# Regrouping of the adjacency stream into five-row groups with a new ring, PSUM and tail layout, and buffer reuse for the output

A Trainium2 kernel in raw Bass, reviewed for correctness before it was run.

## The reference

~~~python
import numpy as np
import jax
import jax.numpy as jnp
def _softmax(x, axis=-1):
    return jax.nn.softmax(x, axis=axis)
def _gelu(x):
    return jax.nn.gelu(x, approximate=True)
def _silu(x):
    return jax.nn.silu(x)
def _sigmoid(x):
    return jax.nn.sigmoid(x)
def _layernorm(x, axis=-1, eps=1e-05):
    m = jnp.mean(x, axis=axis, keepdims=True)
    v = jnp.var(x, axis=axis, keepdims=True)
    return (x - m) / jnp.sqrt(v + eps)
def _scatter_add(tgt, idx, src, axis=0):
    return tgt.at[idx].add(src)
def _segment_sum(src, seg, n):
    return jax.ops.segment_sum(src, seg, n)
kernel_name = 'mk_adj_resnorm_d1_adj_r2_46d33d'
def setup_inputs(seed: int=0):
    np.random.seed(seed)
    _w = jnp.asarray
    def _rec_inputs():
        import jax
        import jax.numpy as jnp
        _gk = jax.random.key(seed)
        x = -0.000929 + 1 * jax.random.normal(jax.random.fold_in(_gk, 1), (8192, 64), jnp.float32)
        _a = jax.random.bernoulli(jax.random.fold_in(_gk, 2), 0.000488281, (8192, 8192))
        _a = jnp.logical_or(_a, jnp.swapaxes(_a, -1, -2))
        _a = jnp.logical_or(_a, jnp.eye(8192, dtype=bool))
        _af = _a.astype(jnp.float32)
        _af = _af * jax.random.uniform(jax.random.fold_in(_gk, 3), (8192, 8192), jnp.float32, 0.05, 1)
        adj = _af
        return (x, adj)
    x, adj = _rec_inputs()
    def _L0_gnn_setup():
        import jax, jax.numpy as jnp
        import numpy as np
        P_DROP = 0.1
        key = jax.random.key(seed)
        k1, k2, k3 = jax.random.split(key, 3)
        N, D = (8192, 64)
        x = jax.random.normal(k1, (N, D), dtype=jnp.float32)
        adj = jax.random.uniform(k2, (N, N), dtype=jnp.float32)
        u = jax.random.uniform(k3, (N, D), dtype=jnp.float32)
        return {'x': x, 'adj': adj, 'u': u}
    _L0_gnn_all = _L0_gnn_setup()
    _L0_gnn_in = {k: v for k, v in _L0_gnn_all.items() if k in ('u',)}
    del _L0_gnn_all
    return {'x': x, 'adj': adj, 'L0_gnn_u': _L0_gnn_in['u']}
def reference(x, adj, L0_gnn_u):
    import jax
    import jax.numpy as jnp
    def _L0_gnn_ref(x, adj, u):
        import jax, jax.numpy as jnp
        import numpy as np
        P_DROP = 0.1
        keep = (u >= P_DROP).astype(x.dtype)
        x_drop = x * keep / (1.0 - P_DROP)
        return jnp.matmul(adj, x_drop)
    x = _layernorm(x + _L0_gnn_ref(x, adj, L0_gnn_u), axis=-1)
    return x
_drawn_inputs = setup_inputs
def setup_inputs(seed=0):
    import zlib
    import numpy as np
    out = dict(_drawn_inputs(seed))
    spreads = {}
    factors = {}
    for name, (base, spread) in spreads.items():
        noise = np.random.default_rng([zlib.crc32(name.encode()), seed]).standard_normal(out[name].shape)
        drawn = base * np.exp(spread * noise) if base else spread * noise
        out[name] = jnp.asarray(drawn.astype(out[name].dtype))
    for name, factor in factors.items():
        out[name] = (out[name] * factor).astype(out[name].dtype)
    return out
~~~

## The kernel before

This version passed the check below.

~~~python
import concourse.bass as bass
from concourse import mybir
from contextlib import ExitStack
N = 8192
D = 64
P = 128
KT = N // P
P_DROP = 0.1
EPS = 1e-5
R = 8
FULL = 7
SLOT = 8192
SLOTS = 4
NC = KT * R * P // SLOT
MAIN = FULL * NC
RING = SLOTS * SLOT
TAIL = [(4, [8] * 8), (2, [16, 16, 8, 8, 8, 8]), (1, [16] * 4), (1, [16, 16, 8, 8, 6, 4, 3, 2, 1])]
FIRST_ROW = [FULL * R + sum(rows for rows, _ in TAIL[:n]) for n in range(len(TAIL))]
FIRST_PIECE = [sum(len(tiles) for _, tiles in TAIL[:n]) for n in range(len(TAIL))]
WIDE = TAIL[0][1][0] * TAIL[0][0] * P
X_PARTS = 4
PART = KT * D // X_PARTS
PT = KT // X_PARTS
HALF = R * P // 2
assert FULL * R + sum(rows for rows, _ in TAIL) == KT
assert all(sum(tiles) == KT for _, tiles in TAIL)
assert MAIN % SLOTS == 0 and len(TAIL[0][1]) * WIDE == RING
def pieces(n):
    rows, tiles = TAIL[n]
    at = sum(TAIL[m][0] for m in range(n)) * KT * P
    out = []
    for i, count in enumerate(tiles):
        before = sum(tiles[:i])
        out.append((before, count, at + before * rows * P, count * rows * P, (at + before * rows * P) % RING))
    return out
def build(nc: bass.Bass, x: bass.AP, adj: bass.AP, u: bass.AP, out: bass.AP):
    fp32 = mybir.dt.float32
    ALU = mybir.AluOpType
    ACT = mybir.ActivationFunctionType
    x_rows = x.rearrange("(p t) d -> p (t d)", p=P)
    u_rows = u.rearrange("(p t) d -> p (t d)", p=P)
    out_rows = out.rearrange("(p t) d -> p (t d)", p=P)
    adj_main = adj[0:MAIN * P * SLOT].rearrange("(n p c) -> n p c", p=P, c=SLOT)
    def tail_block(start, width):
        first = (MAIN * SLOT + start) * P
        return adj[first:first + width * P].rearrange("(p c) -> p c", p=P)
    with ExitStack() as ctx:
        def sb(name, shape):
            return ctx.enter_context(nc.sbuf_tensor(name, shape, fp32))
        def sem(name):
            return ctx.enter_context(nc.semaphore(name))
        def ps(name, cols):
            return ctx.enter_context(nc.psum_tensor(name, [P, cols], fp32))
        adj_ring = sb("adj_ring", [P, RING])
        x_nat = sb("x_nat", [P, KT * D])
        u_nat = sb("u_nat", [P, KT * D])
        normed = u_nat
        x_drop = sb("x_drop", [P, KT * D])
        identity = sb("identity", [P, P])
        twofold = sb("twofold", [P, D])
        eps = sb("eps", [P, 1])
        acc_sb = sb("acc_sb", [P, HALF])
        summed = sb("summed", [P, R * D])
        stats = sb("stats", [P, R, 6])
        gap = sb("gap", [P, R])
        within = sb("within", [P, R])
        between = sb("between", [P, R])
        squares = sb("squares", [P, R])
        twice_mean = sb("twice_mean", [P, R])
        mean = sb("mean", [P, R])
        std = sb("std", [P, R])
        rstd = sb("rstd", [P, R])
        mean_var = sb("mean_var", [P, 2])
        acc = ps("acc", HALF)
        tail_acc = [ps(f"tail_acc{n}", max(rows, 2) * P // 2) for n, (rows, _) in enumerate(TAIL[:3])]
        last_acc = tail_acc[0]
        back = [ps(f"back{b}", HALF) for b in range(2)]
        final = ps("final", D)
        chunk_loaded = [sem(f"chunk_loaded{s}") for s in range(SLOTS)]
        piece_loaded = [[sem(f"piece_loaded{n}_{i}") for i in range(len(tiles))]
                        for n, (_, tiles) in enumerate(TAIL)]
        adj_used = sem("adj_used")
        x_loaded = sem("x_loaded")
        kept_ready = sem("kept_ready")
        drop_ready = sem("drop_ready")
        zeros_ready = sem("zeros_ready")
        identity_ready = sem("identity_ready")
        twofold_ready = sem("twofold_ready")
        acc_copied = sem("acc_copied")
        back_ready = sem("back_ready")
        sum_ready = sem("sum_ready")
        stats_ready = sem("stats_ready")
        gap_ready = sem("gap_ready")
        parts_ready = sem("parts_ready")
        between_ready = sem("between_ready")
        squares_ready = sem("squares_ready")
        eps_ready = sem("eps_ready")
        std_ready = sem("std_ready")
        rstd_ready = sem("rstd_ready")
        normed_ready = sem("normed_ready")
        final_ready = sem("final_ready")
        final_stats = sem("final_stats")
        final_var = sem("final_var")
        out_stored = sem("out_stored")
        LAST = len(TAIL) - 1
        block = ctx.enter_context(nc.Block())
        @block.sync
        def _(sp):
            for s in range(SLOTS):
                sp.dma_start(adj_ring[:, s * SLOT:(s + 1) * SLOT], adj_main[s]).then_inc(chunk_loaded[s], 16)
            with sp.Fori(1, MAIN // SLOTS) as turn:
                for s in range(SLOTS):
                    sp.wait_ge(adj_used, (turn - 1) * SLOTS + s + 1)
                    sp.dma_start(adj_ring[:, s * SLOT:(s + 1) * SLOT],
                                 adj_main[turn * SLOTS + s]).then_inc(chunk_loaded[s], 16)
            for i, (_, _, start, width, at) in enumerate(pieces(0)):
                sp.wait_ge(adj_used, MAIN - SLOTS + at // SLOT + 1)
                sp.dma_start(adj_ring[:, at:at + width], tail_block(start, width)).then_inc(piece_loaded[0][i], 16)
            for n in range(1, len(TAIL)):
                for i, (_, _, start, width, at) in enumerate(pieces(n)):
                    sp.wait_ge(adj_used, MAIN + (at + width - 1) // WIDE + 1)
                    sp.dma_start(adj_ring[:, at:at + width], tail_block(start, width)).then_inc(piece_loaded[n][i], 16)
        @block.gpsimd
        def _(pool):
            nc.gpsimd.memset(eps[:], EPS).then_inc(eps_ready, 1)
            nc.gpsimd.memset(identity[:], 0.0).then_inc(zeros_ready, 1)
            pool.wait_ge(zeros_ready, 1)
            nc.gpsimd.affine_select(out=identity[:], in_=identity[:], compare_op=ALU.not_equal, fill=1.0,
                                    base=0, pattern=[[-1, P]], channel_multiplier=1).then_inc(identity_ready, 1)
            pool.wait_ge(identity_ready, 1)
            nc.gpsimd.tensor_tensor(twofold[:], identity[:, 0:D], identity[:, D:P], ALU.add).then_inc(twofold_ready, 1)
        @block.scalar
        def _(act):
            def root(n, rows):
                act.wait_ge(squares_ready, n + 1)
                nc.scalar.activation(std[:, 0:rows], squares[:, 0:rows], ACT.Sqrt, scale=1.0 / D,
                                     bias=eps[:]).then_inc(std_ready, 1)
            def store(n, row, rows):
                act.wait_ge(normed_ready, n + 1)
                act.dma_start(out_rows[:, bass.ds(row * D, rows * D)],
                              normed[:, bass.ds(row * D, rows * D)]).then_inc(out_stored, 16)
            act.dma_start(x_nat[:], x_rows).then_inc(x_loaded, 16)
            act.dma_start(u_nat[:], u_rows).then_inc(x_loaded, 16)
            act.wait_ge(eps_ready, 1)
            with act.Fori(0, FULL) as g:
                root(g, R)
                store(g, g * R, R)
            for n in range(LAST):
                root(FULL + n, TAIL[n][0])
                store(FULL + n, FIRST_ROW[n], TAIL[n][0])
            act.wait_ge(final_var, 1)
            nc.scalar.activation(std[:, 0:1], mean_var[:, 1:2], ACT.Sqrt, bias=eps[:]).then_inc(std_ready, 1)
            store(FULL + LAST, FIRST_ROW[LAST], 1)
            act.wait_ge(out_stored, 16 * (FULL + len(TAIL)))
        @block.tensor
        def _(pe):
            def product(into, rows, at, t):
                width = rows * P // 2
                for h in range(2):
                    last = nc.tensor.matmul(into[h * D:(h + 1) * D, 0:width], x_drop[:, t * D:(t + 1) * D],
                                            adj_ring[:, at + h * width:at + (h + 1) * width],
                                            start=(t == 0), stop=(t == KT - 1))
                return last
            def product_of_one(into, at, t):
                h = t % 2
                return nc.tensor.matmul(into[h * D:(h + 1) * D, 0:P], x_drop[:, t * D:(t + 1) * D],
                                        adj_ring[:, at:at + P], start=(t < 2), stop=(t >= KT - 2))
            def turn_back(rows, parts, done):
                for b in range(parts):
                    pe.wait_ge(acc_copied, done + b + 1)
                    for c in range(rows // 2 // parts):
                        at = (b * (rows // 2 // parts) + c) * P
                        last = nc.tensor.transpose(back[b][:, c * P:(c + 1) * P], acc_sb[:, at:at + P], identity[:])
                    last.then_inc(back_ready, 1)
            pe.wait_ge(identity_ready, 1)
            with pe.Fori(0, FULL) as g:
                tiles = SLOT // (R * P)
                for k in range(NC):
                    if k * tiles % PT == 0:
                        pe.wait_ge(drop_ready, k * tiles // PT + 1)
                    s = k % SLOTS
                    pe.wait_ge(chunk_loaded[s], (g * (NC // SLOTS) + k // SLOTS + 1) * 16)
                    for tt in range(tiles):
                        last = product(acc, R, s * SLOT + tt * R * P, k * tiles + tt)
                    last.then_inc(adj_used, 1)
                turn_back(R, 2, g * 2)
            for n, (rows, _) in enumerate(TAIL):
                into = tail_acc[n] if n < LAST else last_acc
                for i, (before, count, _, _, at) in enumerate(pieces(n)):
                    pe.wait_ge(piece_loaded[n][i], 16)
                    for tt in range(count):
                        if rows > 1:
                            last = product(into, rows, at + tt * rows * P, before + tt)
                        else:
                            last = product_of_one(into, at + tt * P, before + tt)
                    last.then_inc(adj_used, 1)
                    if i == 0 and n in (1, 2):
                        turn_back(TAIL[n - 1][0], 1, 2 * FULL + n - 1)
                    if i == 0 and n == 3:
                        pe.wait_ge(acc_copied, 2 * FULL + 3)
                        pe.wait_ge(twofold_ready, 1)
                        nc.tensor.matmul(back[0][:, 0:D], acc_sb[:, 0:P], twofold[:],
                                         start=True, stop=True).then_inc(back_ready, 1)
                    if i == 1 and n == 3:
                        row = FIRST_ROW[LAST]
                        nc.tensor.matmul(final[:], identity[:], x_nat[:, row * D:(row + 1) * D], start=True, stop=False)
            pe.wait_ge(acc_copied, 2 * FULL + 4)
            nc.tensor.matmul(final[:], acc_sb[:, 0:P], twofold[:], start=False, stop=True).then_inc(final_ready, 1)
        @block.vector
        def _(dve):
            def take(into, rows, used, parts):
                dve.wait_ge(adj_used, used)
                width = max(rows, 2) * P // 2 // parts
                for b in range(parts):
                    nc.vector.tensor_copy(acc_sb[:, b * width:(b + 1) * width],
                                          into[:, b * width:(b + 1) * width]).then_inc(acc_copied, 1)
            def normalise(n, row, rows, parts, done):
                width = rows * D // parts
                for b in range(parts):
                    dve.wait_ge(back_ready, done + b + 1)
                    nc.vector.tensor_tensor(summed[:, b * width:(b + 1) * width], back[b][:, 0:width],
                                            x_nat[:, bass.ds(row * D + b * width, width)],
                                            ALU.add).then_inc(sum_ready, 1)
                for r in range(rows):
                    if r % (rows // parts) == 0:
                        dve.wait_ge(sum_ready, done + r * parts // rows + 1)
                    last = nc.vector.bn_stats(stats[:, r, :], summed[:, r * D:(r + 1) * D])
                last.then_inc(stats_ready, 1)
                m0, q0, m1, q1 = (stats[:, 0:rows, i] for i in (1, 2, 4, 5))
                dve.wait_ge(stats_ready, n + 1)
                nc.vector.tensor_tensor(gap[:, 0:rows], m0, m1, ALU.subtract).then_inc(gap_ready, 1)
                nc.vector.tensor_tensor(within[:, 0:rows], q0, q1, ALU.add)
                nc.vector.tensor_tensor(twice_mean[:, 0:rows], m0, m1, ALU.add).then_inc(parts_ready, 1)
                dve.wait_ge(gap_ready, n + 1)
                nc.vector.scalar_tensor_tensor(out=between[:, 0:rows], in0=gap[:, 0:rows], scalar=D / 4,
                                               in1=gap[:, 0:rows], op0=ALU.mult, op1=ALU.mult
                                               ).then_inc(between_ready, 1)
                dve.wait_ge(parts_ready, n + 1)
                nc.vector.tensor_scalar(mean[:, 0:rows], twice_mean[:, 0:rows], 0.5, None, ALU.mult)
                dve.wait_ge(between_ready, n + 1)
                nc.vector.tensor_tensor(squares[:, 0:rows], within[:, 0:rows], between[:, 0:rows],
                                        ALU.add).then_inc(squares_ready, 1)
                dve.wait_ge(std_ready, n + 1)
                nc.vector.reciprocal(rstd[:, 0:rows], std[:, 0:rows]).then_inc(rstd_ready, 1)
                dve.wait_ge(rstd_ready, n + 1)
                for r in range(rows):
                    last = nc.vector.tensor_scalar(normed[:, bass.ds((row + r) * D, D)], summed[:, r * D:(r + 1) * D],
                                                   mean[:, r:r + 1], rstd[:, r:r + 1],
                                                   ALU.subtract, ALU.mult)
                last.then_inc(normed_ready, 1)
                dve.wait_ge(normed_ready, n + 1)
            dve.wait_ge(x_loaded, 32)
            for i in range(X_PARTS):
                cols = slice(i * PART, (i + 1) * PART)
                nc.vector.scalar_tensor_tensor(out=x_drop[:, cols], in0=u_nat[:, cols], scalar=P_DROP,
                                               in1=x_nat[:, cols], op0=ALU.is_ge, op1=ALU.mult
                                               ).then_inc(kept_ready, 1)
                dve.wait_ge(kept_ready, i + 1)
                nc.vector.tensor_scalar(x_drop[:, cols], x_drop[:, cols], 1.0 / (1.0 - P_DROP), None,
                                        ALU.mult).then_inc(drop_ready, 1)
            with dve.Fori(0, FULL) as g:
                take(acc, R, (g + 1) * NC, 2)
                normalise(g, g * R, R, 2, g * 2)
            for n in range(LAST):
                take(tail_acc[n], TAIL[n][0], MAIN + FIRST_PIECE[n] + len(TAIL[n][1]), 1)
                normalise(FULL + n, FIRST_ROW[n], TAIL[n][0], 1, 2 * FULL + n)
            take(last_acc, 1, MAIN + FIRST_PIECE[LAST] + len(TAIL[LAST][1]), 1)
            dve.wait_ge(final_ready, 1)
            nc.vector.bn_stats(stats[:, 0, :], final[:]).then_inc(final_stats, 1)
            dve.wait_ge(final_stats, 1)
            nc.vector.bn_aggr(mean_var[:], stats[:, 0, :]).then_inc(final_var, 1)
            dve.wait_ge(std_ready, FULL + LAST + 1)
            nc.vector.reciprocal(rstd[:, 0:1], std[:, 0:1]).then_inc(rstd_ready, 1)
            dve.wait_ge(rstd_ready, FULL + LAST + 1)
            row = FIRST_ROW[LAST]
            nc.vector.tensor_scalar(normed[:, row * D:(row + 1) * D], final[:], mean_var[:, 0:1], rstd[:, 0:1],
                                    ALU.subtract, ALU.mult).then_inc(normed_ready, 1)
def kernel(x, adj, L0_gnn_u):
    import numpy as np
    import concourse.bacc as bacc
    from concourse.bass_utils import run_bass_kernel_spmd
    x, adj, u = np.asarray(x), np.asarray(adj), np.asarray(L0_gnn_u)
    by_row = adj.reshape(P, KT, P, KT)
    blocks = np.empty(N * N, adj.dtype)
    tiles = SLOT // (R * P)
    for g in range(FULL):
        part = by_row[:, g * R:(g + 1) * R].reshape(P, R // 2, 2, P, NC, tiles).transpose(4, 3, 5, 2, 1, 0)
        blocks[g * NC * P * SLOT:(g + 1) * NC * P * SLOT].reshape(part.shape)[...] = part
    for n, (rows, _) in enumerate(TAIL):
        h = 2 if rows > 1 else 1
        group = by_row[:, FIRST_ROW[n]:FIRST_ROW[n] + rows].reshape(P, rows // h, h, P, KT).transpose(3, 4, 2, 1, 0)
        for before, count, start, width, _ in pieces(n):
            first = (MAIN * SLOT + start) * P
            part = group[:, before:before + count]
            blocks[first:first + width * P].reshape(part.shape)[...] = part
    arrays = {"x": x, "adj_blocks": blocks, "u": u}
    nc = bacc.Bacc("TRN2", target_bir_lowering=False, num_devices=1)
    args = [nc.dram_tensor(name, a.shape, mybir.dt.from_np(a.dtype), kind="ExternalInput").ap()
            for name, a in arrays.items()]
    out = nc.dram_tensor("out", (N, D), mybir.dt.float32, kind="ExternalOutput").ap()
    build(nc, *args, out)
    r = run_bass_kernel_spmd(nc, [arrays], core_ids=[0])
    return r.results[0]["out"]
~~~

## The change

The kernel streams the adjacency matrix through a larger SBUF ring in twelve groups of five row-blocks, three DMA slots per group, with a short tail of three rows and then one. Even and odd contraction tiles accumulate in the two partition halves of a PSUM bank, and a matmul with `twofold` adds the halves and turns the result back in one step. `u` is loaded into `x_drop` and the normalised rows overwrite `x_nat`, which frees a 16 KiB buffer for the ring. Stores are merged to one per four groups, and the last three tiles of the last row go straight into `final` to shorten the end of the kernel.

~~~diff
--- before.py
+++ after.py
@@ -6,44 +6,51 @@
 P = 128
 KT = N // P
 P_DROP = 0.1
 EPS = 1e-5
-R = 8
-FULL = 7
-SLOT = 8192
-SLOTS = 4
-NC = KT * R * P // SLOT
-MAIN = FULL * NC
-RING = SLOTS * SLOT
-TAIL = [(4, [8] * 8), (2, [16, 16, 8, 8, 8, 8]), (1, [16] * 4), (1, [16, 16, 8, 8, 6, 4, 3, 2, 1])]
+R = 5
+FULL = 12
+TILE = R * P
+SLOT_TILES = [22, 22, 20]
+SLOT_FIRST = [sum(SLOT_TILES[:s]) for s in range(len(SLOT_TILES))]
+SLOTS = len(SLOT_TILES)
+MAIN = FULL * SLOTS
+RING = KT * TILE
+COLS = TILE // 2
+SPLIT = TILE // COLS
+TAIL = [(3, [17, 14, 11, 9, 7, 6]), (1, [14, 12, 9, 8, 6, 5, 4, 3, 2, 1])]
+LAST = len(TAIL) - 1
 FIRST_ROW = [FULL * R + sum(rows for rows, _ in TAIL[:n]) for n in range(len(TAIL))]
 FIRST_PIECE = [sum(len(tiles) for _, tiles in TAIL[:n]) for n in range(len(TAIL))]
-WIDE = TAIL[0][1][0] * TAIL[0][0] * P
+DIRECT = 2
+HALVED = KT - sum(TAIL[LAST][1][-DIRECT:])
+STORED = 4
 X_PARTS = 4
 PART = KT * D // X_PARTS
 PT = KT // X_PARTS
-HALF = R * P // 2
-assert FULL * R + sum(rows for rows, _ in TAIL) == KT
-assert all(sum(tiles) == KT for _, tiles in TAIL)
-assert MAIN % SLOTS == 0 and len(TAIL[0][1]) * WIDE == RING
+assert FULL * R + sum(rows for rows, _ in TAIL) == KT and FULL % STORED == 0
+assert all(sum(tiles) == KT for _, tiles in TAIL) and sum(SLOT_TILES) == KT
 def pieces(n):
     rows, tiles = TAIL[n]
     at = sum(TAIL[m][0] for m in range(n)) * KT * P
     out = []
     for i, count in enumerate(tiles):
         before = sum(tiles[:i])
-        out.append((before, count, at + before * rows * P, count * rows * P, (at + before * rows * P) % RING))
+        out.append((before, count, at + before * rows * P, count * rows * P))
     return out
 def build(nc: bass.Bass, x: bass.AP, adj: bass.AP, u: bass.AP, out: bass.AP):
     fp32 = mybir.dt.float32
     ALU = mybir.AluOpType
     ACT = mybir.ActivationFunctionType
     x_rows = x.rearrange("(p t) d -> p (t d)", p=P)
     u_rows = u.rearrange("(p t) d -> p (t d)", p=P)
     out_rows = out.rearrange("(p t) d -> p (t d)", p=P)
-    adj_main = adj[0:MAIN * P * SLOT].rearrange("(n p c) -> n p c", p=P, c=SLOT)
+    adj_main = adj[0:FULL * P * RING].rearrange("(g c) -> g c", g=FULL)
+    def slot_block(s):
+        first, width = SLOT_FIRST[s] * TILE * P, SLOT_TILES[s] * TILE * P
+        return adj_main[:, first:first + width].rearrange("g (p c) -> g p c", p=P)
     def tail_block(start, width):
-        first = (MAIN * SLOT + start) * P
+        first = (FULL * RING + start) * P
         return adj[first:first + width * P].rearrange("(p c) -> p c", p=P)
     with ExitStack() as ctx:
         def sb(name, shape):
             return ctx.enter_context(nc.sbuf_tensor(name, shape, fp32))
@@ -52,15 +59,14 @@
         def ps(name, cols):
             return ctx.enter_context(nc.psum_tensor(name, [P, cols], fp32))
         adj_ring = sb("adj_ring", [P, RING])
         x_nat = sb("x_nat", [P, KT * D])
-        u_nat = sb("u_nat", [P, KT * D])
-        normed = u_nat
         x_drop = sb("x_drop", [P, KT * D])
+        normed = x_nat
         identity = sb("identity", [P, P])
         twofold = sb("twofold", [P, D])
         eps = sb("eps", [P, 1])
-        acc_sb = sb("acc_sb", [P, HALF])
+        acc_sb = sb("acc_sb", [P, TILE])
         summed = sb("summed", [P, R * D])
         stats = sb("stats", [P, R, 6])
         gap = sb("gap", [P, R])
         within = sb("within", [P, R])
@@ -70,23 +76,24 @@
         mean = sb("mean", [P, R])
         std = sb("std", [P, R])
         rstd = sb("rstd", [P, R])
         mean_var = sb("mean_var", [P, 2])
-        acc = ps("acc", HALF)
-        tail_acc = [ps(f"tail_acc{n}", max(rows, 2) * P // 2) for n, (rows, _) in enumerate(TAIL[:3])]
-        last_acc = tail_acc[0]
-        back = [ps(f"back{b}", HALF) for b in range(2)]
-        final = ps("final", D)
+        acc = [ps(f"acc{b}", 512) for b in range(SPLIT)]
+        tail_acc = [ps(f"tail_acc{n}", 512) for n in range(len(TAIL))]
+        back = ps("back", 512)
+        final = ps("final", 512)
+        x_loaded = sem("x_loaded")
+        u_loaded = sem("u_loaded")
         chunk_loaded = [sem(f"chunk_loaded{s}") for s in range(SLOTS)]
         piece_loaded = [[sem(f"piece_loaded{n}_{i}") for i in range(len(tiles))]
                         for n, (_, tiles) in enumerate(TAIL)]
         adj_used = sem("adj_used")
-        x_loaded = sem("x_loaded")
         kept_ready = sem("kept_ready")
         drop_ready = sem("drop_ready")
         zeros_ready = sem("zeros_ready")
         identity_ready = sem("identity_ready")
         twofold_ready = sem("twofold_ready")
+        halved_ready = sem("halved_ready")
         acc_copied = sem("acc_copied")
         back_ready = sem("back_ready")
         sum_ready = sem("sum_ready")
         stats_ready = sem("stats_ready")
@@ -97,30 +104,30 @@
         eps_ready = sem("eps_ready")
         std_ready = sem("std_ready")
         rstd_ready = sem("rstd_ready")
         normed_ready = sem("normed_ready")
-        final_ready = sem("final_ready")
         final_stats = sem("final_stats")
         final_var = sem("final_var")
         out_stored = sem("out_stored")
-        LAST = len(TAIL) - 1
         block = ctx.enter_context(nc.Block())
         @block.sync
         def _(sp):
+            def load(s, group):
+                first, width = SLOT_FIRST[s] * TILE, SLOT_TILES[s] * TILE
+                sp.dma_start(adj_ring[:, first:first + width], slot_block(s)[group]).then_inc(chunk_loaded[s], 16)
+            sp.dma_start(x_nat[:], x_rows).then_inc(x_loaded, 16)
+            sp.dma_start(x_drop[:], u_rows).then_inc(u_loaded, 16)
             for s in range(SLOTS):
-                sp.dma_start(adj_ring[:, s * SLOT:(s + 1) * SLOT], adj_main[s]).then_inc(chunk_loaded[s], 16)
-            with sp.Fori(1, MAIN // SLOTS) as turn:
+                load(s, 0)
+            with sp.Fori(1, FULL) as group:
                 for s in range(SLOTS):
-                    sp.wait_ge(adj_used, (turn - 1) * SLOTS + s + 1)
-                    sp.dma_start(adj_ring[:, s * SLOT:(s + 1) * SLOT],
-                                 adj_main[turn * SLOTS + s]).then_inc(chunk_loaded[s], 16)
-            for i, (_, _, start, width, at) in enumerate(pieces(0)):
-                sp.wait_ge(adj_used, MAIN - SLOTS + at // SLOT + 1)
-                sp.dma_start(adj_ring[:, at:at + width], tail_block(start, width)).then_inc(piece_loaded[0][i], 16)
-            for n in range(1, len(TAIL)):
-                for i, (_, _, start, width, at) in enumerate(pieces(n)):
-                    sp.wait_ge(adj_used, MAIN + (at + width - 1) // WIDE + 1)
-                    sp.dma_start(adj_ring[:, at:at + width], tail_block(start, width)).then_inc(piece_loaded[n][i], 16)
+                    sp.wait_ge(adj_used, (group - 1) * SLOTS + s + 1)
+                    load(s, group)
+            for n in range(len(TAIL)):
+                for i, (_, _, at, width) in enumerate(pieces(n)):
+                    slot = sum(at + width > first * TILE for first in SLOT_FIRST)
+                    sp.wait_ge(adj_used, MAIN - SLOTS + slot)
+                    sp.dma_start(adj_ring[:, at:at + width], tail_block(at, width)).then_inc(piece_loaded[n][i], 16)
         @block.gpsimd
         def _(pool):
             nc.gpsimd.memset(eps[:], EPS).then_inc(eps_ready, 1)
             nc.gpsimd.memset(identity[:], 0.0).then_inc(zeros_ready, 1)
@@ -134,97 +141,81 @@
             def root(n, rows):
                 act.wait_ge(squares_ready, n + 1)
                 nc.scalar.activation(std[:, 0:rows], squares[:, 0:rows], ACT.Sqrt, scale=1.0 / D,
                                      bias=eps[:]).then_inc(std_ready, 1)
-            def store(n, row, rows):
-                act.wait_ge(normed_ready, n + 1)
-                act.dma_start(out_rows[:, bass.ds(row * D, rows * D)],
-                              normed[:, bass.ds(row * D, rows * D)]).then_inc(out_stored, 16)
-            act.dma_start(x_nat[:], x_rows).then_inc(x_loaded, 16)
-            act.dma_start(u_nat[:], u_rows).then_inc(x_loaded, 16)
             act.wait_ge(eps_ready, 1)
-            with act.Fori(0, FULL) as g:
-                root(g, R)
-                store(g, g * R, R)
+            with act.Fori(0, FULL // STORED) as o:
+                for i in range(STORED):
+                    root(o * STORED + i, R)
+                act.wait_ge(normed_ready, (o + 1) * STORED)
+                cols = bass.ds(o * (STORED * R * D), STORED * R * D)
+                act.dma_start(out_rows[:, cols], normed[:, cols]).then_inc(out_stored, 16)
             for n in range(LAST):
                 root(FULL + n, TAIL[n][0])
-                store(FULL + n, FIRST_ROW[n], TAIL[n][0])
+            act.wait_ge(normed_ready, FULL + LAST)
+            cols = slice(FULL * R * D, (KT - 1) * D)
+            act.dma_start(out_rows[:, cols], normed[:, cols]).then_inc(out_stored, 16)
             act.wait_ge(final_var, 1)
             nc.scalar.activation(std[:, 0:1], mean_var[:, 1:2], ACT.Sqrt, bias=eps[:]).then_inc(std_ready, 1)
-            store(FULL + LAST, FIRST_ROW[LAST], 1)
-            act.wait_ge(out_stored, 16 * (FULL + len(TAIL)))
+            act.wait_ge(normed_ready, FULL + LAST + 1)
+            cols = slice((KT - 1) * D, KT * D)
+            act.dma_start(out_rows[:, cols], normed[:, cols]).then_inc(out_stored, 16)
+            act.wait_ge(out_stored, 16 * (FULL // STORED + 2))
         @block.tensor
         def _(pe):
-            def product(into, rows, at, t):
-                width = rows * P // 2
-                for h in range(2):
-                    last = nc.tensor.matmul(into[h * D:(h + 1) * D, 0:width], x_drop[:, t * D:(t + 1) * D],
-                                            adj_ring[:, at + h * width:at + (h + 1) * width],
-                                            start=(t == 0), stop=(t == KT - 1))
-                return last
-            def product_of_one(into, at, t):
+            def product(into, cols, at, t, end):
                 h = t % 2
-                return nc.tensor.matmul(into[h * D:(h + 1) * D, 0:P], x_drop[:, t * D:(t + 1) * D],
-                                        adj_ring[:, at:at + P], start=(t < 2), stop=(t >= KT - 2))
-            def turn_back(rows, parts, done):
-                for b in range(parts):
-                    pe.wait_ge(acc_copied, done + b + 1)
-                    for c in range(rows // 2 // parts):
-                        at = (b * (rows // 2 // parts) + c) * P
-                        last = nc.tensor.transpose(back[b][:, c * P:(c + 1) * P], acc_sb[:, at:at + P], identity[:])
-                    last.then_inc(back_ready, 1)
-            pe.wait_ge(identity_ready, 1)
+                return nc.tensor.matmul(into[h * D:(h + 1) * D, 0:cols], x_drop[:, t * D:(t + 1) * D],
+                                        adj_ring[:, at:at + cols], start=(t < 2), stop=(t >= end - 2))
+            def turn_back(rows, done):
+                pe.wait_ge(acc_copied, done + 1)
+                for r in range(rows):
+                    last = nc.tensor.matmul(back[:, r * D:(r + 1) * D], acc_sb[:, r * P:(r + 1) * P], twofold[:],
+                                            start=True, stop=True)
+                last.then_inc(back_ready, 1)
+            pe.wait_ge(twofold_ready, 1)
             with pe.Fori(0, FULL) as g:
-                tiles = SLOT // (R * P)
-                for k in range(NC):
-                    if k * tiles % PT == 0:
-                        pe.wait_ge(drop_ready, k * tiles // PT + 1)
-                    s = k % SLOTS
-                    pe.wait_ge(chunk_loaded[s], (g * (NC // SLOTS) + k // SLOTS + 1) * 16)
-                    for tt in range(tiles):
-                        last = product(acc, R, s * SLOT + tt * R * P, k * tiles + tt)
+                for s in range(SLOTS):
+                    pe.wait_ge(chunk_loaded[s], (g + 1) * 16)
+                    for pair in range(SLOT_FIRST[s], SLOT_FIRST[s] + SLOT_TILES[s], 2):
+                        if pair % PT == 0:
+                            pe.wait_ge(drop_ready, pair // PT + 1)
+                        for b in range(SPLIT):
+                            for t in (pair, pair + 1):
+                                last = product(acc[b], COLS, t * TILE + b * COLS, t, KT)
                     last.then_inc(adj_used, 1)
-                turn_back(R, 2, g * 2)
+                turn_back(R, g)
             for n, (rows, _) in enumerate(TAIL):
-                into = tail_acc[n] if n < LAST else last_acc
-                for i, (before, count, _, _, at) in enumerate(pieces(n)):
+                for i, (before, count, at, _) in enumerate(pieces(n)):
                     pe.wait_ge(piece_loaded[n][i], 16)
-                    for tt in range(count):
-                        if rows > 1:
-                            last = product(into, rows, at + tt * rows * P, before + tt)
+                    for t in range(before, before + count):
+                        col = at + (t - before) * rows * P
+                        if n < LAST or t < HALVED:
+                            last = product(tail_acc[n], rows * P, col, t, KT if n < LAST else HALVED)
                         else:
-                            last = product_of_one(into, at + tt * P, before + tt)
+                            last = nc.tensor.matmul(final[:, 0:D], adj_ring[:, col:col + P],
+                                                    x_drop[:, t * D:(t + 1) * D], start=False, stop=(t == KT - 1))
                     last.then_inc(adj_used, 1)
-                    if i == 0 and n in (1, 2):
-                        turn_back(TAIL[n - 1][0], 1, 2 * FULL + n - 1)
-                    if i == 0 and n == 3:
-                        pe.wait_ge(acc_copied, 2 * FULL + 3)
-                        pe.wait_ge(twofold_ready, 1)
-                        nc.tensor.matmul(back[0][:, 0:D], acc_sb[:, 0:P], twofold[:],
-                                         start=True, stop=True).then_inc(back_ready, 1)
-                    if i == 1 and n == 3:
-                        row = FIRST_ROW[LAST]
-                        nc.tensor.matmul(final[:], identity[:], x_nat[:, row * D:(row + 1) * D], start=True, stop=False)
-            pe.wait_ge(acc_copied, 2 * FULL + 4)
-            nc.tensor.matmul(final[:], acc_sb[:, 0:P], twofold[:], start=False, stop=True).then_inc(final_ready, 1)
+                    if n == LAST and i == 0:
+                        turn_back(TAIL[n - 1][0], FULL + n - 1)
+                        nc.tensor.matmul(final[:, 0:D], identity[:], x_nat[:, (KT - 1) * D:KT * D],
+                                         start=True, stop=False)
+                    if n == LAST and i == len(TAIL[n][1]) - 2:
+                        pe.wait_ge(acc_copied, FULL + LAST + 1)
+                        nc.tensor.matmul(final[:, 0:D], acc_sb[:, 0:P], twofold[:], start=False, stop=False)
         @block.vector
         def _(dve):
-            def take(into, rows, used, parts):
+            def take(into, cols, used):
                 dve.wait_ge(adj_used, used)
-                width = max(rows, 2) * P // 2 // parts
-                for b in range(parts):
-                    nc.vector.tensor_copy(acc_sb[:, b * width:(b + 1) * width],
-                                          into[:, b * width:(b + 1) * width]).then_inc(acc_copied, 1)
-            def normalise(n, row, rows, parts, done):
-                width = rows * D // parts
-                for b in range(parts):
-                    dve.wait_ge(back_ready, done + b + 1)
-                    nc.vector.tensor_tensor(summed[:, b * width:(b + 1) * width], back[b][:, 0:width],
-                                            x_nat[:, bass.ds(row * D + b * width, width)],
-                                            ALU.add).then_inc(sum_ready, 1)
+                for b, part in enumerate(into):
+                    last = nc.vector.tensor_copy(acc_sb[:, b * cols:(b + 1) * cols], part[:, 0:cols])
+                last.then_inc(acc_copied, 1)
+            def normalise(n, row, rows):
+                dve.wait_ge(back_ready, n + 1)
+                nc.vector.tensor_tensor(summed[:, 0:rows * D], back[:, 0:rows * D], x_nat[:, bass.ds(row * D, rows * D)],
+                                        ALU.add).then_inc(sum_ready, 1)
+                dve.wait_ge(sum_ready, n + 1)
                 for r in range(rows):
-                    if r % (rows // parts) == 0:
-                        dve.wait_ge(sum_ready, done + r * parts // rows + 1)
                     last = nc.vector.bn_stats(stats[:, r, :], summed[:, r * D:(r + 1) * D])
                 last.then_inc(stats_ready, 1)
                 m0, q0, m1, q1 = (stats[:, 0:rows, i] for i in (1, 2, 4, 5))
                 dve.wait_ge(stats_ready, n + 1)
@@ -248,52 +239,51 @@
                                                    mean[:, r:r + 1], rstd[:, r:r + 1],
                                                    ALU.subtract, ALU.mult)
                 last.then_inc(normed_ready, 1)
                 dve.wait_ge(normed_ready, n + 1)
-            dve.wait_ge(x_loaded, 32)
+            dve.wait_ge(x_loaded, 16)
+            dve.wait_ge(u_loaded, 16)
             for i in range(X_PARTS):
                 cols = slice(i * PART, (i + 1) * PART)
-                nc.vector.scalar_tensor_tensor(out=x_drop[:, cols], in0=u_nat[:, cols], scalar=P_DROP,
+                nc.vector.scalar_tensor_tensor(out=x_drop[:, cols], in0=x_drop[:, cols], scalar=P_DROP,
                                                in1=x_nat[:, cols], op0=ALU.is_ge, op1=ALU.mult
                                                ).then_inc(kept_ready, 1)
                 dve.wait_ge(kept_ready, i + 1)
                 nc.vector.tensor_scalar(x_drop[:, cols], x_drop[:, cols], 1.0 / (1.0 - P_DROP), None,
                                         ALU.mult).then_inc(drop_ready, 1)
             with dve.Fori(0, FULL) as g:
-                take(acc, R, (g + 1) * NC, 2)
-                normalise(g, g * R, R, 2, g * 2)
+                take(acc, COLS, (g + 1) * SLOTS)
+                normalise(g, g * R, R)
             for n in range(LAST):
-                take(tail_acc[n], TAIL[n][0], MAIN + FIRST_PIECE[n] + len(TAIL[n][1]), 1)
-                normalise(FULL + n, FIRST_ROW[n], TAIL[n][0], 1, 2 * FULL + n)
-            take(last_acc, 1, MAIN + FIRST_PIECE[LAST] + len(TAIL[LAST][1]), 1)
-            dve.wait_ge(final_ready, 1)
-            nc.vector.bn_stats(stats[:, 0, :], final[:]).then_inc(final_stats, 1)
+                rows = TAIL[n][0]
+                take([tail_acc[n]], rows * P, MAIN + FIRST_PIECE[n] + len(TAIL[n][1]))
+                normalise(FULL + n, FIRST_ROW[n], rows)
+            take([tail_acc[LAST]], P, MAIN + FIRST_PIECE[LAST] + len(TAIL[LAST][1]) - DIRECT)
+            dve.wait_ge(adj_used, MAIN + FIRST_PIECE[LAST] + len(TAIL[LAST][1]))
+            nc.vector.bn_stats(stats[:, 0, :], final[:, 0:D]).then_inc(final_stats, 1)
             dve.wait_ge(final_stats, 1)
             nc.vector.bn_aggr(mean_var[:], stats[:, 0, :]).then_inc(final_var, 1)
             dve.wait_ge(std_ready, FULL + LAST + 1)
             nc.vector.reciprocal(rstd[:, 0:1], std[:, 0:1]).then_inc(rstd_ready, 1)
             dve.wait_ge(rstd_ready, FULL + LAST + 1)
-            row = FIRST_ROW[LAST]
-            nc.vector.tensor_scalar(normed[:, row * D:(row + 1) * D], final[:], mean_var[:, 0:1], rstd[:, 0:1],
+            nc.vector.tensor_scalar(normed[:, (KT - 1) * D:KT * D], final[:, 0:D], mean_var[:, 0:1], rstd[:, 0:1],
                                     ALU.subtract, ALU.mult).then_inc(normed_ready, 1)
 def kernel(x, adj, L0_gnn_u):
     import numpy as np
     import concourse.bacc as bacc
     from concourse.bass_utils import run_bass_kernel_spmd
     x, adj, u = np.asarray(x), np.asarray(adj), np.asarray(L0_gnn_u)
-    by_row = adj.reshape(P, KT, P, KT)
+    by_row = adj.reshape(P, KT, P, KT).transpose(1, 3, 2, 0)
     blocks = np.empty(N * N, adj.dtype)
-    tiles = SLOT // (R * P)
+    def put(first, row, rows, before, count):
+        part = by_row[row:row + rows, before:before + count].transpose(2, 1, 0, 3)
+        blocks[first:first + part.size].reshape(part.shape)[...] = part
     for g in range(FULL):
-        part = by_row[:, g * R:(g + 1) * R].reshape(P, R // 2, 2, P, NC, tiles).transpose(4, 3, 5, 2, 1, 0)
-        blocks[g * NC * P * SLOT:(g + 1) * NC * P * SLOT].reshape(part.shape)[...] = part
+        for s, (before, count) in enumerate(zip(SLOT_FIRST, SLOT_TILES)):
+            put((g * RING + before * TILE) * P, g * R, R, before, count)
     for n, (rows, _) in enumerate(TAIL):
-        h = 2 if rows > 1 else 1
-        group = by_row[:, FIRST_ROW[n]:FIRST_ROW[n] + rows].reshape(P, rows // h, h, P, KT).transpose(3, 4, 2, 1, 0)
-        for before, count, start, width, _ in pieces(n):
-            first = (MAIN * SLOT + start) * P
-            part = group[:, before:before + count]
-            blocks[first:first + width * P].reshape(part.shape)[...] = part
+        for before, count, at, _ in pieces(n):
+            put((FULL * RING + at) * P, FIRST_ROW[n], rows, before, count)
     arrays = {"x": x, "adj_blocks": blocks, "u": u}
     nc = bacc.Bacc("TRN2", target_bir_lowering=False, num_devices=1)
     args = [nc.dram_tensor(name, a.shape, mybir.dt.from_np(a.dtype), kind="ExternalInput").ap()
             for name, a in arrays.items()]
~~~

## The check

The check is the build for the chip, then a run in the instruction-level simulator with its race detector on. The run must end, and the outputs must be finite and agree with the reference within bounds. The ways it can end:

A. it passes
B. a data race: two accesses to the same memory (SBUF, PSUM or DRAM) that nothing orders, a PSUM bank conflict among them
C. a semaphore race: a wait that different increments can meet, or an increment or clear that is not ordered with a wait and can change what the wait sees
D. deadlock or hang: instructions wait on each other for ever, whether the build finds the cycle, the simulator stops, or the run times out
E. NaN or inf turns up in an output or on the way
F. wrong values: finite, but they differ from the reference by more than the check allows
G. a read of memory that was never written or still holds another tile's data, or an access out of bounds
H. the build refuses the kernel: no space, an operand or instruction that the hardware rules do not allow, or a check of the builder such as low-precision accumulation
I. the chip stops the program with an error

## The review, before the run

**Space.** `adj_ring` is 64·640·4 = 160 KiB per partition, and `x_nat` and `x_drop` add 16 KiB each. `acc_sb`, `summed` and the rest add about 5 KiB, so the total is near 197 KiB. The Trainium skill's SBUF page leaves about 208 KiB on trn2, so this fits, although it is past 192 KiB. PSUM holds six tensors of `[P, 512]` fp32, one bank each, out of eight.

**Host layout.** `put` writes (k partition, t, r, output partition), so tile t of a group starts at `t * TILE` with row r at `r * P`. `slot_block` uses the same offsets with group stride P·RING. The tail begins at FULL·RING·P on both sides, and the sizes sum to 8192². A slot row is at most 56,320 bytes.

**Ring reuse.** SP waits for `(group - 1) * SLOTS + s + 1`, and PE increments `adj_used` once per slot. Each `chunk_loaded[s]` has only one DMA in flight. Tail pieces lie at columns 0 to 32767 without overlap. The wait `MAIN - SLOTS + slot` covers the highest slot touched: the piece ending at 16128 crosses 14080 and waits for 35.

**Main accumulation.** Even t writes partitions 0–63 and odd t writes 64–127. `start=(t < 2)` therefore clears separate quadrants, and `stop` falls on t = 62 and 63. Slot sizes are even, so no pair crosses a slot. `drop_ready` is waited at pairs 0, 16, 32 and 48, matching 1024-column parts.

**PSUM and `acc_sb` handover.**
- PE cannot restart `acc` before `turn_back(R, g)` has waited for `acc_copied` ≥ g+1. That increment sits on the second of two in-order copies.
- DVE rewrites `acc_sb` only after `back_ready` ≥ g+1.
- PE rewrites `back` only after the next `acc_copied`, which follows DVE's read of `back`.
- The five matmuls in `back` are each start and stop on separate columns. A later start clears bits, not data.
- `twofold[k, d]` is 1 at k = d and k = d+64, so the halves are summed correctly.

**Tail counts.**
- Tail 0 ends at `adj_used` = 42, which `take` waits for.
- The first eight pieces of the last row hold 61 tiles = `HALVED` and end at 50, the value of the second `take`. `stop` falls on t = 59 and 60, one per half.
- `turn_back(3, 12)` waits for 13, and the last copy makes 14, which PE waits for after piece 8.
- `final` opens with identity·x and adds t = 61 and 62, the halved sum, then t = 63 with `stop`. DVE reads it at 52. No other start touches that bank.
- The direct matmul has `adj_ring` as the stationary operand and yields [output partition, d] as needed.
- No cycle: DVE's last `take` needs `back_ready` 13, which PE produces after piece 0, well before it waits for 14.

**`normed = x_nat`.** This alias deserves the least trust. DVE reads each row before row 63 into `summed` and waits for `sum_ready` before overwriting it. The whole of `x_drop` is computed first. PE reads only row 63, before later matmuls whose `adj_used` increments DVE awaits at 52 before writing row 63. Store DMAs read rows that are not written again.

**`u` in `x_drop`.** The in-place compare and multiply uses identical addresses, and `kept_ready` orders the scaling. PE waits for `drop_ready`.

**ACT.** The roots of one trip now run without a `normed_ready` wait between them. `squares_ready` for n+1 comes after DVE's `rstd_ready` wait for n, so `std` is not overwritten early. Stores cover rows 0–59 in three trips, then 60–62, then 63. `out_stored` ends at 80 = 16·5, and `normed_ready` ends at 14.

**Numerics.** Everything stays fp32 and only the summation order changes. All bytes read are written first.

Chances: A 87%, B 3%, C 2%, D 2%, E 0.5%, F 2%, G 0.5%, H 2.5%, I 0.5%.

Forecast: A.

## The result

The version passed the check. It also gave the right result on a Trainium2 chip.

## Why

**Five-row ring.** In the group loop, each slot is refilled only after `sp.wait_ge(adj_used, (group - 1) * SLOTS + s + 1)`, and PE raises `adj_used` once per slot, after that slot's last matmul. Before reading a slot, PE waits for `(g + 1) * 16` on its `chunk_loaded[s]`. The counts 22, 22 and 20 are all even, so `for t in (pair, pair + 1)` never reaches into the next slot. An odd count would have read a tile of a slot not yet waited for, and added it twice.

**Tail loads into the same ring.** The ring's slots start at columns 0, 14080 and 28160. The third three-row piece covers 11904 to 16128, so `at + width > first * TILE` counts two slots and the wait is 36 − 3 + 2 = 35. Had the count used `at` alone, the wait would be 34, and the DMA could have overwritten slot 1 while the last group still read it.

**Halves in PSUM.** Even t lands on partitions 0–63 and odd t on 64–127, so the two `start=(t < 2)` matmuls clear different quadrants. The Trainium skill, "PSUM — Partial Sum Buffer", says such groups are independent. The sum of the halves comes from `twofold`, whose column d holds a one in rows d and d + 64.

**One copy increment per group.** `take` raises `acc_copied` only on the last copy, and `turn_back(R, g)` waits for g + 1. PE reaches the next group's `start` after that wait, so `acc` has been read by then. DVE waits for `back_ready` g + 1 before it copies into `acc_sb` again, so PE has finished reading it.

**The last row.** The first eight pieces hold 61 tiles, equal to `HALVED`. They bring `adj_used` to 36 + 6 + 8 = 50, which is what `take([tail_acc[LAST]], P, ... - DIRECT)` waits for.

In PE's code, the wait for `acc_copied` 14 comes after the ninth piece and before the tenth. If `- DIRECT` had been left out, DVE would wait for 52. That value comes only after the tenth piece, so PE would wait on DVE's copy and DVE on PE's last matmul, for ever.

`final` gets its one `start=True` from the identity product after the first piece. Everything later has `start=False`, and DVE reads it at 52.

**Aliases.** `normed = x_nat` holds for these reasons. The whole `x_drop` loop, with a `kept_ready` wait after each read of `x_nat`, precedes the first `normalise` in DVE's queue, and each group's x is added into `summed` before `dve.wait_ge(sum_ready, n + 1)`. PE's read of row 63 precedes the last matmul counted in the wait for 52, after which that row is overwritten.

`u` in `x_drop` is compared in place at equal addresses. The scaling waits for `kept_ready`, and PE waits for `drop_ready`.

Removing `u_nat` is also what makes the ring fit. The total is about 197 KiB per partition, and another 16 KiB would make about 213, above the roughly 208 usable.

**What is not settled.** The slips named here were not run. No timing is shown, so it is open whether the regrouping is faster.

## On a chip

A simulator pass alone leaves open whether the accumulation flags act the same on silicon; the Trainium skill, "PSUM — Partial Sum Buffer", says mistakes there give wrong numbers without an error and that status bits persist from earlier kernels. Each accumulation here opens with `start` in every quadrant it uses, and the reported Trainium2 run gave the right result, which answers the question for that run only.

## The review in hindsight

The forecast was right. The deciding steps were the counts for the tail: 35 for the piece that crosses column 14080, 50 and 52 for the two DVE waits, and 13 and 14 for `acc_copied`. These close both the overwrite of the ring and the possible cycle between PE and DVE.

The `normed = x_nat` alias was rightly named as the place to trust least, and it was closed by the order of DVE's queue with its `kept_ready` and `sum_ready` waits, and by the wait for 52.

Two small orderings went unmentioned. PE now waits for `twofold_ready` instead of `identity_ready`; this still covers `identity`, since Pool waits for `identity_ready` before it builds `twofold`. PE also reads `x_nat` with no wait on `x_loaded`; `drop_ready` covers it, since DVE waits for `x_loaded` first. Neither changes the forecast.

## What to carry to other kernels

When a ring is cut into uneven slots and later refilled in pieces of other widths, compute each piece's end column and check that its wait covers the highest slot it touches. When a producer waits in the middle of its work for a consumer, check that the count the consumer waits for is reached before that point in the producer's code. When an output takes over an input's buffer, list every remaining reader on every engine and find the wait that puts each before the overwrite.
